# A change to a kernel

A Trainium2 kernel in Tile. Each change is traced through the code before it is run; then its result is given, and at the end why.

## The inputs

From the reference program:

~~~python
kernel_name = 'mk_prb_d1_jaxref_r4_eb16c9'
_drawn_inputs = setup_inputs
def setup_inputs(seed: int=0):
    np.random.seed(seed)
    _w = jnp.asarray
    def _L0_attn_setup():
        import jax, jax.numpy as jnp
        import numpy as np
        D_MODEL = 256
        STATE_DIM = 64
        BATCH = 4
        SEQ_LEN = 1024
        key = jax.random.key(seed)
        k_u, k_B, k_C = jax.random.split(key, 3)
        u = jax.random.normal(k_u, (BATCH, SEQ_LEN, D_MODEL), dtype=jnp.float32)
        log_lambda = jnp.linspace(2.94, 4.6, STATE_DIM, dtype=jnp.float32)
        B_w = jax.random.normal(k_B, (STATE_DIM, D_MODEL), dtype=jnp.float32) / np.sqrt(D_MODEL)
        C_w = jax.random.normal(k_C, (D_MODEL, STATE_DIM), dtype=jnp.float32) / np.sqrt(STATE_DIM)
        D = jnp.ones((D_MODEL,), dtype=jnp.float32)
        return {'u': u, 'log_lambda': log_lambda, 'B_w': B_w, 'C_w': C_w, 'D': D}
    _L0_attn_in = _L0_attn_setup()
    def _L0_ffn_setup():
        import jax, jax.numpy as jnp
        import numpy as np
        B, S, D, E, F = (4, 512, 256, 8, 1024)
        MIN_CAPACITY = 4
        def _make_waff():
            g = D // E
            scale = E / D
            w = np.zeros((E, D), np.float32)
            for i in range(E):
                w[i, i * g:(i + 1) * g] = scale
            return jnp.asarray(w)
        key = jax.random.key(seed)
        ks = jax.random.split(key, 6)
        inputs = jax.random.normal(ks[0], (B, S, D), dtype=jnp.float32)
        W1 = jax.random.normal(ks[1], (E, D, F), dtype=jnp.float32) * (1.0 / np.sqrt(D))
        b1 = jnp.zeros((E, F), dtype=jnp.float32)
        W2 = jax.random.normal(ks[2], (E, F, D), dtype=jnp.float32) * (1.0 / np.sqrt(F))
        b2 = jnp.zeros((E, D), dtype=jnp.float32)
        return {'inputs': inputs, 'waff': _make_waff(), 'W1': W1, 'b1': b1, 'W2': W2, 'b2': b2, 'affinity_threshold': jnp.float32(0.5)}
    _L0_ffn_in = _L0_ffn_setup()
    _d = {'L0_attn_u': _L0_attn_in['u'], 'L0_attn_log_lambda': _L0_attn_in['log_lambda'], 'L0_attn_B_w': _L0_attn_in['B_w'], 'L0_attn_C_w': _L0_attn_in['C_w'], 'L0_attn_D': _L0_attn_in['D'], 'L0_ffn_waff': _L0_ffn_in['waff'], 'L0_ffn_W1': _L0_ffn_in['W1'], 'L0_ffn_b1': _L0_ffn_in['b1'], 'L0_ffn_W2': _L0_ffn_in['W2'], 'L0_ffn_b2': _L0_ffn_in['b2'], 'L0_ffn_affinity_threshold': _L0_ffn_in['affinity_threshold']}
    _x0 = _d['L0_attn_u']
    _d['L0_attn_u'] = jax.random.normal(jax.random.fold_in(jax.random.key(seed), 1), (16, 512, 256), dtype=_x0.dtype)
    del _x0
    return _d
def setup_inputs(seed=0):
    import zlib
    import numpy as np
    out = dict(_drawn_inputs(seed))
    spreads = {'L0_attn_D': (1.0, 0.2), 'L0_ffn_b1': (0.0, 0.302), 'L0_ffn_b2': (0.0, 0.1)}
    factors = {}
    for name, (base, spread) in spreads.items():
        noise = np.random.default_rng([zlib.crc32(name.encode()), seed]).standard_normal(out[name].shape)
        drawn = base * np.exp(spread * noise) if base else spread * noise
        out[name] = jnp.asarray(drawn.astype(out[name].dtype))
    for name, factor in factors.items():
        out[name] = (out[name] * factor).astype(out[name].dtype)
    return out
~~~

## The kernel

This version passes the check below. Parts that the changes do not touch are left out, as marked.

~~~python
from contextlib import ExitStack
import concourse.bass as bass
import concourse.tile as tile
from concourse import mybir
from concourse._compat import with_exitstack
from concourse.masks import make_identity
F32 = mybir.dt.float32
BF16 = mybir.dt.bfloat16
I32 = mybir.dt.int32
AF = mybir.ActivationFunctionType
ALU = mybir.AluOpType
AX = mybir.AxisListType
P = 128
B, S, D = 16, 512, 256
NS = 64
NE = 8
NF = 1024
NC = S // P
NT = B * NC
NTOK = B * S
ND = D // P
NFC = NF // P
HB = B // 2
HT = NT // 2
HTOK = NTOK // 2
PAIR = 2 * P
NP1 = 9
NP2 = (NTOK - NP1 * PAIR) // PAIR
NSING = (NTOK - NP1 * PAIR + NE * (P - 1)) // P - 2 * NP2
NG2 = NP2 + NSING
NSELDOM = 2
NHI1 = 2 * NP1
NHI2 = 2 * NP2 + NSING
WROW = ND * NF + NFC * D + NFC
NST = 4
ROW = NST + D
FAR = 16384.0
BIG = 8192.0
LN_EPS = 1e-5
AFF_EPS = 1e-9
MIN_CAPACITY = 4.0
CH = 8
# ... lines 43 to 58 left out
):
    nc = tc.nc
    PSUM = bass.MemoryType.PSUM
    dram = ctx.enter_context(tc.tile_pool(name="dram", bufs=1, space=bass.MemoryType.DRAM))
    row_d = dram.tile([NTOK, ROW], F32, name="row_d")
    st_d = dram.tile([HTOK, NST], F32, name="st_d")
    z_d = dram.tile([NE, D], F32, name="z_d")
    x_rows = xp.rearrange("q p (k d) -> (q p k) d", d=D)
    const = ctx.enter_context(tc.tile_pool(name="const", bufs=1))
    wpool = ctx.enter_context(tc.tile_pool(name="wpool", bufs=3))
    xsp = ctx.enter_context(tc.tile_pool(name="xs", bufs=3))
    hid = ctx.enter_context(tc.tile_pool(name="hid", bufs=2))
    held = ctx.enter_context(tc.tile_pool(name="held", bufs=NP1))
    ps_x = ctx.enter_context(tc.tile_pool(name="ps_x", bufs=1, space=PSUM))
    ps_h = ctx.enter_context(tc.tile_pool(name="ps_h", bufs=2, space=PSUM))
    ps_o = ctx.enter_context(tc.tile_pool(name="ps_o", bufs=1, space=PSUM))
    ps_f = ctx.enter_context(tc.tile_pool(name="ps_f", bufs=1, space=PSUM))
    ps_m = ctx.enter_context(tc.tile_pool(name="ps_m", bufs=1, space=PSUM))
    front_pools = ExitStack()
    fcon = front_pools.enter_context(tc.tile_pool(name="fcon", bufs=1))
    ident = const.tile([P, P], F32, name="ident")
    make_identity(nc, ident)
    ones = const.tile([P, P], F32, name="ones")
    nc.gpsimd.memset(ones, 1.0)
    wcat = fcon.tile([P, ND, NS + NE], F32, name="wcat")
    cw_sb = fcon.tile([P, D], F32, name="cw_sb")
    d_sb = const.tile([P, D], F32, name="d_sb")
    lam = const.tile([P, 1], F32, name="lam")
    thr_sb = const.tile([P, 1], F32, name="thr_sb")
    b1_sb = const.tile([P, NE, NFC], F32, name="b1_sb")
    b2_sb = const.tile([NE, D], F32, name="b2_sb")
    nc.scalar.dma_start(out=wcat[:, :, :NS], in_=bwT.rearrange("(dc p) n -> p dc n", p=P))
    nc.scalar.dma_start(out=wcat[:, :, NS:], in_=waffT.rearrange("(dc p) e -> p dc e", p=P))
    for h in range(2):
        nc.scalar.dma_start(out=lam[h * NS : (h + 1) * NS, :], in_=log_lambda.unsqueeze(1))
        nc.scalar.dma_start(out=cw_sb[h * NS : (h + 1) * NS, :], in_=cwT)
    nc.scalar.dma_start(out=d_sb, in_=dskip.partition_broadcast(P))
    nc.scalar.dma_start(out=thr_sb, in_=thr.partition_broadcast(P))
    nc.scalar.dma_start(out=b1_sb, in_=b1.rearrange("p (e c) -> p e c", e=NE))
    nc.scalar.dma_start(out=b2_sb, in_=b2)
    def iota(pattern, name, mult=0, base=0, dt=F32):
        t = const.tile([P] + [n for _, n in pattern], dt, name=name)
        nc.gpsimd.iota(t, pattern, base=base, channel_multiplier=mult, allow_small_or_imprecise_dtypes=True)
        return t
    nc.scalar.activation(lam, lam, AF.Exp, scale=-1.0)
    nc.vector.tensor_scalar_add(lam, lam, 1.0)
    nc.vector.reciprocal(lam, lam)
    ones_s = const.tile([P, S], F32, name="ones_s")
    nc.vector.memset(ones_s, 1.0)
    lam_all = fcon.tile([P, S], F32, name="lam_all")
    nc.vector.tensor_scalar(lam_all, ones_s, lam, None, ALU.mult)
    wide = fcon.tile([P, 2, ND, P], F32, name="wide")
    nc.vector.memset(wide, 0.0)
    wmean = fcon.tile([P, NS + NE], F32, name="wmean")
    wn = const.tile([P, NE], F32, name="wn")
    with tc.tile_pool(name="ps_w", bufs=1, space=PSUM) as ps_w:
        pw = ps_w.tile([P, 2, NS + NE], F32, name="pw")
        for dc in range(ND):
            nc.tensor.matmul(out=pw[:, 0, :], lhsT=ones, rhs=wcat[:, dc, :], start=(dc == 0), stop=(dc == ND - 1))
        nc.vector.tensor_scalar(wmean, pw[:, 0, :], -1.0 / D, None, ALU.mult)
        for dc in range(ND):
            nc.vector.tensor_add(wide[:, 0, dc, 0 : NS + NE], wcat[:, dc, :], wmean)
            nc.vector.tensor_add(wide[:, 1, dc, NS : 2 * NS], wcat[:, dc, :NS], wmean[:, :NS])
            nc.vector.tensor_add(wide[:, 1, dc, 0:NE], wcat[:, dc, NS:], wmean[:, NS:])
        wsq = fcon.tile([P, ND, NE], F32, name="wsq")
        nc.vector.tensor_mul(wsq, wcat[:, :, NS:], wcat[:, :, NS:])
        for dc in range(ND):
            nc.tensor.matmul(out=pw[:, 1, :NE], lhsT=ones, rhs=wsq[:, dc, :], start=(dc == 0), stop=(dc == ND - 1))
        wss = const.tile([P, NE], F32, name="wss")
        nc.vector.tensor_copy(wss, pw[:, 1, :NE])
        wr = const.tile([P, NE], F32, name="wr")
# ... lines 130 to 139 left out
    ones_b = const.tile([P, P], BF16, name="ones_b")
    nc.vector.tensor_copy(ones_b, ones)
    tri = const.tile([P, P], BF16, name="tri")
    nc.gpsimd.affine_select(
        out=tri, in_=ones_b, compare_op=ALU.is_gt, fill=0.0, base=0, pattern=[[1, P]], channel_multiplier=-1
    )
    vals = const.tile([P, 2, HT, 2], BF16, name="vals")
    u_i = iota([[1, NC], [NC, 2]], "u_i", mult=2 * NC, dt=I32)
    v_i = iota([[0, 1]], "v_i", mult=1, dt=I32)
    v_t = iota([[HB * NC // 2, 2], [0, NC], [NC, HB // 2], [0, 2]], "v_t", base=1)
    v_f = const.tile([P, 1], F32, name="v_f")
    nc.vector.tensor_single_scalar(u_i, u_i, 255, ALU.bitwise_and)
# ... lines 152 to 154 left out
    vals6 = vals.rearrange("p h (c q s) k -> p h c q s k", c=NC, s=2)
    for hf in range(2):
        nc.vector.tensor_copy(vals6[:, hf, :, :, :, 0], u_i.unsqueeze(2).to_broadcast([P, NC, HB // 2, 2]))
        nc.vector.tensor_scalar(vals6[:, hf, :, :, :, 1], v_t[:, hf], v_f, None, ALU.add)
    mvr = const.tile([P, B, NC, NST], F32, name="mvr")
    eps4 = const.tile([P, 1], F32, name="eps4")
    nc.vector.memset(eps4, 0.25 * LN_EPS)
    half = const.tile([P, 1], F32, name="half")
    nc.vector.memset(half, 0.5)
    one = const.tile([P, 1], F32, name="one")
    nc.vector.memset(one, 1.0)
    numr = const.tile([P, S], F32, name="numr")
    aff = const.tile([P, 2, NC, HB, NE], F32, name="aff")
    disp = const.tile([P, 2, HT, NE], BF16, name="disp")
    rank = const.tile([P, 2, NE, HT], F32, name="rank")
    base1 = const.tile([P, NE], F32, name="base1")
    lo1 = const.tile([P, NT, P], BF16, name="lo1")
    pt1 = const.tile([P, HT, 2, NHI1], BF16, name="pt1")
    lo = const.tile([P, 2, HT], F32, name="lo")
    n1 = const.tile([P, NE], F32, name="n1")
    p1 = const.tile([P, NE], F32, name="p1")
    inv1 = const.tile([P, NHI1], I32, name="inv1")
    out1 = const.tile([P, NHI1], I32, name="out1")
    inv_g = const.tile([P, NHI2], I32, name="inv_g")
    inv_s = const.tile([P, NHI2], I32, name="inv_s")
    gei1 = const.tile([P, NP1], I32, name="gei1")
    gei2 = const.tile([P, NG2], I32, name="gei2")
    singles = const.tile([P, 1], I32, name="singles")
    mslot1 = const.tile([P, NHI1], F32, name="mslot1")
    mslot2 = const.tile([P, NHI2], F32, name="mslot2")
    call = const.tile([P, D], F32, name="call")
    lead = [0.0]
    def pe(work):
        lead[0] += work
    def dve(work):
        lead[0] -= work
    NQ = B // 2
    xts, x4s, burs, hTs, halfs, prss, rows_out = {}, {}, {}, {}, {}, {}, {}
    def load_x(q, x4=None):
        for h in range(2):
            t = x4[h] if x4 else fx.tile([P, NC, D], F32, name="x4", bufs=4)
            nc.sync.dma_start(out=t, in_=xp[q].rearrange("p (h c d) -> p h c d", h=2, c=NC)[:, h])
            x4s[q, h] = t
    def load_xt(q, xt2=None):
        xts[q] = xt2 or fx.tile([P, 2, ND, S], F32, name="xt2", bufs=2)
        nc.sync.dma_start(out=xts[q], in_=xt[q].rearrange("p (h dc s) -> p h dc s", h=2, dc=ND))
    def project(q, parts=(0, 1)):
        if 0 in parts:
            burs[q] = held.tile([P, S], F32, name="bur", tag="y")
        bur = burs[q]
        for h in parts:
            pb = (ps_f, ps_m)[h].tile([P, S], F32, name="pb", tag="fm"[h])
            pe(1.9)
            m = P if h else NS + NE
            for dc in range(ND):
                nc.tensor.matmul(
                    out=pb[:m, :],
                    lhsT=wide[:, h, dc, :m],
                    rhs=xts[q][:, h, dc, :],
                    start=(dc == 0),
                    stop=(dc == ND - 1),
                )
            rows = slice(h * NS, (h + 1) * NS)
            nrow = (1 - h) * NS
            npart = fin.tile([P, S], F32, name="npart", bufs=3)
            nc.scalar.copy(npart[nrow : nrow + NE, :], pb[nrow : nrow + NE, :])
            k = 2 * q + h
            queue = nc.gpsimd if q < NQ // 2 else nc.scalar
            queue.dma_start(out=numr[k * NE : (k + 1) * NE, :], in_=npart[nrow : nrow + NE, :])
            nc.scalar.copy(bur[rows, :], pb[rows, :])
    def moments(q, parts=(0, 1)):
        for h in parts:
            st = fin.tile([P, NC, 6], F32, name="st", bufs=2)
            for c in range(NC):
                nc.vector.bn_stats(out=st[:, c, :], in_=x4s[q, h][:, c, :])
            for c in range(NC):
                nc.vector.bn_aggr(out=mvr[:, 2 * q + h, c, 0:2], in_=st[:, c, :])
            dve(1.8)
    def roots(q):
        r0 = fin.tile([P, 2, NC], F32, name="r0", bufs=4)
        r2 = fin.tile([P, 2, NC], F32, name="r2", bufs=4)
        var = mvr[:, 2 * q : 2 * (q + 1), :, 1]
        nc.vector.tensor_scalar(r2, var, 0.25, 0.25 * LN_EPS, ALU.mult, ALU.add)
        sd = mvr[:, 2 * q : 2 * (q + 1), :, 3]
        if q >= NQ // 2:
            root = half.unsqueeze(1).to_broadcast([P, 2, NC])
            nc.gpsimd.tensor_tensor(r0, r2, root, ALU.pow)
            r3 = fin.tile([P, 2, NC], F32, name="r3", bufs=2)
            nc.gpsimd.tensor_scalar_max(r3, var, 1e-30)
            nc.gpsimd.tensor_tensor(sd, r3, root, ALU.pow)
        else:
            nc.scalar.activation(r0, var, AF.Sqrt, scale=0.25, bias=eps4)
            nc.scalar.activation(sd, var, AF.Sqrt)
        halfs[q] = r0, r2
    def inverses(q):
        r0, r2 = halfs[q]
        r1 = fin.tile([P, 2, NC], F32, name="r1", bufs=2)
        nc.vector.reciprocal(r1, r0)
        nc.vector.tensor_mul(r1, r1, r2)
        nc.vector.tensor_add(r1, r1, r0)
        nc.vector.reciprocal(mvr[:, 2 * q : 2 * (q + 1), :, 2], r1)
        if q < NQ // 2:
            nc.gpsimd.dma_start(
                out=st_d[2 * q * S : 2 * (q + 1) * S, :].rearrange("(p t) k -> p (t k)", p=P),
                in_=mvr[:, 2 * q : 2 * (q + 1), :, :].rearrange("p b c k -> p (b c k)"),
            )
    def scaled(q, bank=None, tag="f"):
        prs = (bank or ps_f).tile([P, NC, P], F32, name="prs", tag=tag)
        pe(1.1)
        for c in range(NC):
            for h in range(2):
                nc.tensor.matmul(
                    out=prs[h * NS : (h + 1) * NS, c, :],
                    lhsT=mvr[:, 2 * q + h, c, 2:3].to_broadcast([P, NS]),
                    rhs=ident,
                    start=True,
                    stop=True,
                )
        prss[q] = prs
    def recur(q):
        dve(2.4)
        nc.vector.tensor_mul(burs[q], burs[q], prss[q].rearrange("n c p -> n (c p)"))
        hT = hTs[q] = fin.tile([P, S], F32, name="hT", bufs=3)
        nc.vector.tensor_tensor_scan(
            out=hT, data0=lam_all, data1=burs[q], initial=0.0, op0=ALU.mult, op1=ALU.add
        )
    def outputs(q, parts=(0, 1)):
        hTc = hTs[q].rearrange("n (c p) -> n c p", c=NC)
        if 0 in parts:
            rows_out[q] = fin.tile([P, 2, NC, ROW], F32, name="yrow", bufs=2)
            nc.scalar.copy(rows_out[q][:, :, :, 0:NST], mvr[:, 2 * q : 2 * (q + 1), :, :])
        for c2 in parts:
            pe(1.5)
            py = [ps_y.tile([P, 2, D], F32, name=f"py{h}") for h in range(2)]
            for k in range(2):
                c = 2 * c2 + k
                for h in range(2):
                    rows = slice(h * NS, (h + 1) * NS)
                    nc.tensor.matmul(
                        out=py[h][:, k, :], lhsT=hTc[rows, c, :], rhs=cw_sb[rows, :], start=True, stop=True
                    )
            for h in range(2):
                nc.scalar.copy(rows_out[q][:, h, 2 * c2 : 2 * c2 + 2, NST:], py[h])
        if 1 in parts:
            nc.scalar.dma_start(
                out=row_d[2 * q * S : 2 * (q + 1) * S, :].rearrange("(p t) d -> p (t d)", p=P),
                in_=rows_out[q].rearrange("p h c d -> p (h c d)"),
            )
    def urgent():
        return tc.high_priority()
    def small(pool, name, n=NE):
        return pool.tile([P, n], F32, name=name)
    def shifted(pool, name, v, add, bits):
        i = pool.tile([P, NE], I32, name=f"{name}_i")
        r = small(pool, name)
        nc.vector.tensor_scalar(i, v, float(add), None, ALU.add)
        nc.vector.tensor_single_scalar(i, i, bits, ALU.logical_shift_right)
        nc.vector.tensor_copy(r, i)
        return r
    def summed(pool, name, v):
        r = small(pool, name)
        nc.vector.tensor_tensor_scan(
            out=r, data0=ones_s[:, :NE], data1=v, initial=0.0, op0=ALU.mult, op1=ALU.add
        )
        return r
    known = {}
    def ranks(hf, rt, banks, tags):
        shape = [P, NC, HB]
        full = [P, HT, NE]
        def stat(k):
            return mvr[:, hf * HB : (hf + 1) * HB, :, k].rearrange("p b c -> p c b")
        xi = rt.tile(shape, F32, name="xi")
        nc.vector.tensor_scalar_max(xi, stat(3), 1e-30)
# ... lines 328 to 332 left out
        den = rt.tile(full, F32, name="den", tag="den")
        nc.vector.tensor_tensor(
            den,
            xi.rearrange("p c b -> p (c b)").unsqueeze(2).to_broadcast(full),
            wn.unsqueeze(1).to_broadcast(full),
            ALU.mult,
        )
        nc.vector.tensor_scalar_add(den, den, AFF_EPS)
        yield 1.2
        nc.vector.reciprocal(den, den)
        yield 1.8
        nc.vector.tensor_tensor(
            den.rearrange("p (c b) e -> p c b e", c=NC),
            den.rearrange("p (c b) e -> p c b e", c=NC),
            stat(2).unsqueeze(3).to_broadcast([P, NC, HB, NE]),
            ALU.mult,
        )
        yield 0.5
        pn = banks[0].tile([P, NC, HB * NE], F32, name="pn", tag=tags[0])
        rows = slice(hf * HB * NE, (hf + 1) * HB * NE)
        numc = numr.rearrange("k (c p) -> k c p", c=NC)
        for c in range(NC):
            nc.tensor.transpose(pn[:, c, :], numc[rows, c, :], ident[rows, rows])
        yield None
        aff3 = aff[:, hf].rearrange("p c b e -> p (c b) e")
        nc.vector.tensor_tensor(aff3, den, pn.rearrange("p c (b e) -> p (c b) e", e=NE), ALU.mult)
        if hf:
            known["affinities"] = True
        best = rt.tile([P, HT], F32, name="best")
        bneg = rt.tile(full, F32, name="bneg", tag="bneg")
        nc.vector.tensor_reduce(best, aff3, AX.X, ALU.max)
        yield 1.0
        e_neg3 = iota_e.unsqueeze(1).to_broadcast(full)
        nc.vector.tensor_tensor(bneg, aff3, best.unsqueeze(2).to_broadcast(full), ALU.is_equal)
        nc.vector.tensor_mul(bneg, bneg, e_neg3)
        yield 1.0
        nc.vector.tensor_reduce(best, bneg, AX.X, ALU.min)
        nc.vector.tensor_tensor(disp[:, hf], best.unsqueeze(2).to_broadcast(full), e_neg3, ALU.is_equal)
        yield 1.0
        yield None
        by_e = disp[:, hf].rearrange("p t e -> p e t")
        pr = banks[1].tile([P, 2, NE, HT], F32, name="pp", tag=tags[1])
        nc.tensor.matmul(out=pr[:, 1], lhsT=ones_b, rhs=by_e, start=True, stop=True)
        nc.tensor.matmul(out=pr[:, 0], lhsT=tri, rhs=by_e, start=True, stop=True)
        yield None
        run = rt.tile([P, NE, HT], F32, name="run")
# ... lines 379 to 386 left out
        ex = rt.tile([P, NE, HT], F32, name="ex")
        nc.vector.tensor_sub(ex, run, pr[:, 1])
        yield 1.2
        first = small(rt, "first")
        count = small(rt, "count")
        nc.vector.tensor_copy(first, ex[:, :, 0])
        nc.vector.tensor_sub(count, run[:, :, HT - 1], first)
        nc.vector.tensor_add(rank[:, hf], ex, pr[:, 0])
        yield 0.9
        return first, count
    def experts_of(rt, tag, g_e, ge_i, ends):
        for g0, n, end in ends:
            ge = rt.tile([P, n, NE], F32, name=f"ge{tag}{g0}")
            nc.vector.tensor_tensor(
                ge,
                end.unsqueeze(1).to_broadcast([P, n, NE]),
                iota_g[:, :n].unsqueeze(2).to_broadcast([P, n, NE]),
                ALU.is_le,
            )
            nc.vector.tensor_reduce(g_e[:, g0 : g0 + n], ge, AX.X, ALU.add)
        nc.vector.tensor_scalar_min(ge_i, g_e, float(NE - 1))
    def halves(rt, tag, slot, n):
        s_i = rt.tile([P, n], I32, name=f"s_i{tag}")
        hi = rt.tile([P, n], F32, name=f"hi{tag}")
        nc.vector.tensor_copy(s_i, slot)
        nc.vector.tensor_single_scalar(s_i, s_i, 7, ALU.logical_shift_right)
        nc.vector.tensor_copy(hi, s_i)
        return hi
    def low_rows_act(hf, t0):
        rows = lo1[:, hf * HT + t0 : hf * HT + t0 + CH, :]
        for t in range(CH):
            nc.scalar.activation(rows[:, t, :], iota_lo, AF.Abs, scale=-1.0, bias=lo[:, hf, t0 + t : t0 + t + 1])
        nc.scalar.activation(rows, rows, AF.Relu, scale=-1.0, bias=one)
    def low_rows(hf, t0):
        nc.vector.tensor_tensor(
            lo1[:, hf * HT + t0 : hf * HT + t0 + CH, :],
            iota_lo.unsqueeze(1).to_broadcast([P, CH, P]),
            lo[:, hf, t0 : t0 + CH].unsqueeze(2).to_broadcast([P, CH, P]),
            ALU.is_equal,
        )
    def tokens(rt, tag, row, row_i, n):
        k_i = rt.tile([P, n], I32, name=f"k_i{tag}")
        p_i = rt.tile([P, n], I32, name=f"p_i{tag}")
        k = rt.tile([P, n], F32, name=f"k{tag}")
        p = rt.tile([P, n], F32, name=f"p{tag}")
# ... lines 432 to 434 left out
        nc.vector.tensor_copy(k, k_i)
        nc.vector.tensor_copy(p, p_i)
        nc.vector.scalar_tensor_tensor(out=k, in0=k, scalar=float(P - 1), in1=row, op0=ALU.mult, op1=ALU.add)
        nc.vector.scalar_tensor_tensor(out=k, in0=p, scalar=-7.0, in1=k, op0=ALU.mult, op1=ALU.add)
        return k
    def first_routing(rt):
        first, count = yield from ranks(0, rt, (ps_h, ps_h), ("ph", "ph"))
        avail = shifted(rt, "avail", count, 0, 8)
        a_end = summed(rt, "a_end", avail)
        room = small(rt, "room")
        before = small(rt, "before")
        nc.vector.tensor_sub(before, a_end, avail)
        nc.vector.tensor_scalar(room, before, -1.0, float(NP1), ALU.mult, ALU.add)
# ... lines 448 to 452 left out
        nc.vector.scalar_tensor_tensor(
            out=off, in0=before, scalar=float(PAIR), in1=first, op0=ALU.mult, op1=ALU.subtract
        )
        nc.vector.tensor_add(lim, before, p1)
        nc.vector.tensor_scalar_mul(lim, lim, float(PAIR))
        shape = [P, NE, HT]
        slot = rt.tile(shape, F32, name="slot1")
        far = rt.tile(shape, F32, name="far1")
# ... lines 461 to 464 left out
        pos = rt.tile([P, HT], F32, name="pos1")
# ... lines 466 to 471 left out
        eq = rt.tile([P, HT, NHI1], BF16, name="eq1")
# ... lines 473 to 477 left out
        )
        for k in range(2):
            nc.vector.tensor_tensor(
                pt1[:, :, k, :], eq, vals[:, 0, :, k].unsqueeze(2).to_broadcast([P, HT, NHI1]), ALU.mult
            )
        pv = ps_o.tile([P, 2, NHI1], F32, name="pv1", tag="po")
        for t0 in range(0, HT, CH):
            if t0 < HT - CH:
                low_rows(0, t0)
            for t in range(t0, t0 + CH):
                nc.tensor.matmul(
                    out=pv.rearrange("p k h -> p (k h)"),
                    lhsT=lo1[:, t, :],
# ... lines 491 to 496 left out
        nc.vector.tensor_tensor(inv1, token, pv[:, 0, :], ALU.add)
        nc.vector.tensor_copy(n1, count)
        nc.vector.tensor_copy(base1, first)
        yield 0.0
    def second_routing(rt, pt2, ps):
        first, count = yield from ranks(1, rt, (ps, ps), ("m", "m"))
        took = small(rt, "took")
        nc.vector.tensor_scalar_mul(took, p1, float(PAIR))
        left = small(rt, "left")
        nc.vector.tensor_add(left, n1, count)
        nc.vector.tensor_sub(left, left, took)
        q_e = shifted(rt, "q_e", left, P - 1, 8)
# ... lines 509 to 545 left out
        nc.vector.tensor_sub(jump, jump, lim)
        offs = [small(rt, f"off2{hf}") for hf in range(2)]
        nc.vector.tensor_sub(took, bound, took)
        nc.vector.tensor_sub(offs[0], took, base1)
        nc.vector.tensor_sub(offs[1], took, first)
        nc.vector.tensor_add(offs[1], offs[1], n1)
        yield 1.8
# ... lines 553 to 555 left out
        pos = rt.tile([P, 2, HT], F32, name="pos2")
        for hf in range(2):
            shape = [P, NE, HT]
            def over(v):
                return v.unsqueeze(2).to_broadcast(shape)
            slot = rt.tile(shape, F32, name="slot2", tag="den")
            far = rt.tile(shape, F32, name="far2", tag="bneg")
            nc.vector.tensor_tensor(slot, rank[:, hf], over(offs[hf]), ALU.add)
            nc.vector.tensor_tensor(far, slot, over(bound), ALU.is_lt)
            yield 0.9
# ... lines 566 to 570 left out
            yield 0.9
            nc.vector.tensor_mul(slot, slot, disp[:, hf].rearrange("p t e -> p e t"))
            nc.vector.tensor_reduce(pos[:, hf], slot.rearrange("p e t -> p t e"), AX.X, ALU.add)
            yield 1.3
        pos2 = pos.rearrange("p h t -> p (h t)")
# ... lines 576 to 581 left out
        pv = ps.tile([P, 2, NHI2], F32, name="pv2", tag="m")
        def numbers(t0):
            for t in range(t0, t0 + CH):
                nc.tensor.matmul(
                    out=pv.rearrange("p k h -> p (k h)"),
                    lhsT=lo1[:, t, :],
                    rhs=pt2[:, t].rearrange("p k h -> p (k h)"),
                    start=(t == 0),
                    stop=(t == NT - 1),
                )
        for t0 in range(0, NT, CH):
            ts = slice(t0, t0 + CH)
            eq = rt.tile([P, CH, NHI2], BF16, name="eq2", tag="mp", bufs=2)
# ... lines 595 to 628 left out
    def bias_shares(zp):
        gb = zp.tile([P, NE * (NFC * NE + 1)], F32, name="gb", bufs=1)
# ... lines 631 to 636 left out
        fold = zp.tile([P, NE], F32, name="fold", bufs=1)
        nc.vector.tensor_add(fold, ident[:, 0:NE], ident[:, 32 : 32 + NE])
        nc.vector.tensor_add(fold, fold, ident[:, 64 : 64 + NE])
        crow = zp.tile([P, D], F32, name="crow", bufs=1)
        nc.vector.memset(crow, 0.0)
        pz = ps_f.tile([P, 2, D], F32, name="pz", tag="f")
        w2 = {}
        def load_w2(i):
            e, c = divmod(4 * i, NFC)
            w2[i] = zp.tile([P, 4, D], F32, name="w2s", bufs=2)
            k = ND * NF + c * D
            nc.sync.dma_start(
                out=w2[i], in_=w[e * P : (e + 1) * P, k : k + 4 * D].rearrange("p (c d) -> p c d", c=4)
            )
        def products(i):
            for c in range(4):
                m = 4 * i + c
                j = m % 3
                e = m // NFC
                nc.tensor.matmul(
                    out=pz[32 * j : 32 * j + NE, 0, :],
                    lhsT=gb[:, m * NE + 0 : (m + 1) * NE],
                    rhs=w2[i][:, c, :],
                    start=(m < 3),
                    stop=(m >= NE * NFC - 3),
                )
        def shares():
            for j in range(3):
                nc.scalar.copy(crow[32 * j : 32 * j + NE, :], pz[32 * j : 32 * j + NE, 0, :])
            pca = ps_f.tile([P, 2, D], F32, name="pca", tag="f")
            nc.tensor.matmul(out=pca[:, 0, :], lhsT=ones, rhs=crow, start=True, stop=False)
            nc.tensor.matmul(out=pca[:, 0, :], lhsT=ones[:NE, :], rhs=b2_sb, start=False, stop=True)
            nc.tensor.matmul(out=pca[:NE, 1, :], lhsT=fold, rhs=crow, start=True, stop=True)
            nc.scalar.copy(call, pca[:, 0, :])
            z8 = zp.tile([NE, D], F32, name="z8", bufs=1)
            nc.scalar.copy(z8, pca[:NE, 1, :])
            nc.scalar.dma_start(out=z_d, in_=z8)
        return load_w2, products, shares
    def behind(transfer, event):
        if event is not None:
            tc.add_manual_dep(
                transfer.ins,
                event.ins.name,
                mybir.DependencyInfo(mybir.DependencyClass.Sync, mybir.DependencyReason.DATA),
                reason="begun where the queues have room",
            )
    def gather(t, src, idx, event=None):
        begun = nc.gpsimd.indirect_dma_start(
            out=t, out_offset=None, in_=src, in_offset=bass.IndirectOffsetOnAxis(ap=idx, axis=0)
        )
        behind(begun, event)
    def expert(g, gei):
        return nc.sync.value_load(gei[0:1, g : g + 1], min_val=0, max_val=NE - 1)
    def weights(e, event=None):
        ws = wpool.tile([P, WROW], F32, name="ws", tag="ws")
        behind(nc.sync.dma_start(out=ws, in_=w[bass.ds(e * P, P), :]), event)
        return ws
    def bias_row(e):
        zb = fp.tile([P, D], F32, name="zb", bufs=3)
        nc.sync.dma_start(out=zb, in_=z_d[bass.ds(e, 1), :].to_broadcast([P, D]))
        return zb
    def turned(xn, n, px_pool):
        px = px_pool.tile([P, ND, PAIR], F32, name="px", tag="px")
        for dc in range(ND):
            for s in range(n):
                nc.tensor.transpose(px[:, dc, s * P : (s + 1) * P], xn[:, s, dc * P : (dc + 1) * P], ident)
        xsT = hid.tile([P, ND, PAIR], F32, name="xsT")
        pe(0.35 * n)
        dve(0.1 + 0.3 * n)
        return xsT, nc.vector.tensor_copy(xsT[:, :, : n * P], px[:, :, : n * P])
    def hidden(ws, xsT, n, po_pool, between):
# ... lines 708 to 711 left out
        hs = hid.tile([P, NFC, PAIR], F32, name="hs", tag="hs")
        for c2 in range(NFC // 2):
            ph = ps_h.tile([P, 2, PAIR], F32, name="ph", tag="ph")
# ... lines 715 to 730 left out
        po = po_pool.tile([P, 2, D], F32, name="po", tag="po")
# ... lines 732 to 744 left out
    def rows_of(src_x, src_row, inv, k0, n, events, stats_only=False):
        if stats_only:
            xs = xsp.tile([P, 2, D], F32, name="xs")
            yr = xsp.tile([P, 2, NST], F32, name="st")
        else:
            xs = fp.tile([P, 2, D], F32, name="sums", bufs=7)
            yr = fp.tile([P, 2, ROW], F32, name="yr", bufs=4)
        def get(what):
            for s in range(n):
                k = slice(k0 + s, k0 + s + 1)
                event = events[what] if s == 0 else None
                if what == 0:
                    gather(xs[:, s, :], src_x, inv[:, k], event)
                elif stats_only:
                    gather(yr[:, s, :], st_d, inv[:, k], event)
                else:
                    gather(yr[:, s, :], src_row, inv[:, k], event)
        return xs, yr, get
    def normal(xs, st, n):
        xn = xsp.tile([P, 2, D], F32, name="xn", bufs=2)
        dve(0.45 * n)
        for s in range(n):
            event = nc.vector.tensor_scalar(
                xn[:, s, :], xs[:, s, :], st[:, s, 0:1], st[:, s, 2:3], ALU.subtract, ALU.mult
            )
        return xn, event
    def rests(xs, yr, xn, n):
        v = fp.tile([P, 2, D], F32, name="v", tag="v")
        dve(0.2 + 1.2 * n)
        def over(t):
            return t.unsqueeze(1).to_broadcast([P, n, D])
        r = xs[:, :n, :]
        nc.vector.tensor_add(r, r, yr[:, :n, NST:])
        nc.vector.tensor_tensor(v[:, :n, :], xn[:, :n, :], over(d_sb), ALU.mult)
        nc.vector.tensor_add(r, r, v[:, :n, :])
        nc.vector.tensor_tensor(r, r, over(call), ALU.add)
    def finish(zb, y, r, inv, mslot, k0, n):
        v = fp.tile([P, 2, D], F32, name="w", tag="v")
# ... lines 783 to 801 left out
    def capacity(mk):
        while "affinities" not in known:
            yield None
        affc = mk.tile([P, NC, P], F32, name="affc", tag="affc")
# ... lines 806 to 814 left out
        pa = ps_f.tile([P, S], F32, name="pa", tag="f")
        for c in range(NC):
            nc.tensor.transpose(pa[:, c * P : (c + 1) * P], affc[:, c, :], ident)
        row = known["row"] = mk.tile([P, S], F32, name="row")
# ... lines 819 to 821 left out
        pm = ps_f.tile([P, 1], F32, name="pm", tag="f")
# ... lines 823 to 832 left out
        cap_i = mk.tile([P, 1], I32, name="cap_i")
# ... lines 834 to 837 left out
        above = small(mk, "above", 1)
# ... lines 839 to 843 left out
    def capacity_mask(mk, pt2):
# ... lines 845 to 847 left out
        junk = mk.tile([P, S], F32, name="junk")
        cnt = mk.tile([P, 1], F32, name="cnt")
        plus = mk.tile([P, 1], F32, name="plus")
        sgn = mk.tile([P, 1], F32, name="sgn")
        kth = mk.tile([P, 1], F32, name="kth")
        tmp1 = mk.tile([P, 1], F32, name="tmp1")
# ... lines 854 to 862 left out
        srow = mk.tile([P, S], F32, name="srow", tag="srow")
        nc.vector.tensor_scalar(srow, row, sgn, None, ALU.mult)
        found = mk.tile([P, 1], I32, name="found")
        cand = mk.tile([P, 1], I32, name="cand")
        take = mk.tile([P, 1], I32, name="take")
# ... lines 868 to 877 left out
        least = mk.tile([P, 1], F32, name="least")
        nc.vector.tensor_mul(least, found.bitcast(F32), sgn)
        sel = mk.tile([P, S], F32, name="sel")
# ... lines 881 to 883 left out
        tie = mk.tile([P, S], F32, name="tie", tag="affc")
# ... lines 885 to 899 left out
        ps_s = ps_m.tile([P, S], F32, name="ps_s", tag="m")
# ... lines 901 to 904 left out
        own = mk.tile([P, 2, NC, HB * NE], F32, name="own", tag="srow")
# ... lines 906 to 912 left out
        mtok = mk.tile([P, NT], F32, name="mtok")
        nc.vector.tensor_reduce(mtok, own.rearrange("p h c (b e) -> p (h c b) e", e=NE), AX.X, ALU.add)
        yield 0.8
        for tag, pt, nt, nhi, mslot in (("1", pt1, HT, NHI1, mslot1), ("2", pt2, NT, NHI2, mslot2)):
            pk = ps_m.tile([P, nhi], F32, name=f"pk{tag}", tag="m")
            def held_back(t0, mp):
                for t in range(t0, t0 + CH):
                    nc.tensor.matmul(
                        out=pk, lhsT=lo1[:, t, :], rhs=mp[:, t - t0, :], start=(t == 0), stop=(t == nt - 1)
                    )
            mps = {}
            for t0 in range(0, nt, CH):
                ts = slice(t0, t0 + CH)
                mp = mps[t0] = mk.tile([P, CH, nhi], BF16, name="mp", tag="mp", bufs=2)
                nc.vector.tensor_tensor(
# ... lines 928 to 937 left out
    PE, DVE, ACT, POOL, SP = (e.engine for e in (nc.tensor, nc.vector, nc.scalar, nc.gpsimd, nc.sync))
    HQ = NQ // 2
# ... lines 940 to 947 left out
    AHEAD = 3
    EARLY = 4
    wss, rows, xns, xsTs, zbs, held_y = {}, {}, {}, {}, {}, {}
    events = {}
    def span(i):
        g = order[i] - NP1
        return (2 * i, 2) if g < 0 else (2 * g, 2) if g < NP2 else (NP2 + g, 1)
    def gathered(i, what, event):
        if i >= steps:
            return
        if what == 0:
            two = [None, None]
            if i < NP1:
                rows[i] = (*rows_of(x_rows, row_d[:HTOK, :], inv1, *span(i), two, stats_only=True), two)
            else:
                rows[i] = (*rows_of(x_rows, row_d, inv_g, *span(i), two), two)
        rows[i][3][what] = event
        rows[i][2](what)
    def normed(i):
        if i < steps:
            with urgent():
                xns[i], events[i, "xn"] = normal(*rows[i][:2], span(i)[1])
    def summed_up(i):
        if NP1 <= i < steps:
            rests(*rows[i][:2], xns[i], span(i)[1])
    def turn(i, pool):
        if i < steps:
            with urgent():
                xsTs[i], events[i, "xsT"] = turned(xns[i], span(i)[1], pool)
    def fetched(i, event=None):
        if i < NP1:
            wss[i] = weights(expert(i, gei1), event)
        elif i < steps:
            wss[i] = weights(expert(order[i] - NP1, gei2), event)
    def keep(i, po):
        held_y[i] = held.tile([P, 2, D], F32, name="y", tag="y")
        nc.scalar.copy(held_y[i], po)
    dealt = []
    def fill():
        waiting = []
        while lead[0] > 0 and len(waiting) < len(dealt):
            for work in dealt:
                if work not in waiting:
                    break
            done = next(work, "end")
            if done == "end":
                dealt.remove(work)
            elif done is None:
                waiting.append(work)
            else:
                dve(done)
        lead[0] = min(lead[0], 0.0)
    def drained():
        while dealt:
            lead[0] = 1.0
            fill()
    front_x = ExitStack()
    with front_pools:
        fin = front_pools.enter_context(tc.tile_pool(name="fin", bufs=2))
        ps_y = front_pools.enter_context(tc.tile_pool(name="ps_y", bufs=1, space=PSUM))
        with tc.manual_schedule(engines={PE, DVE, ACT, POOL, SP}):
            fx = front_x.enter_context(tc.tile_pool(name="fx", bufs=2, side="right"))
            rt1 = front_x.enter_context(tc.tile_pool(name="rt1", bufs=1, side="right"))
            early = [wpool.tile([P, WROW], F32, name="early", tag="ws") for j in range(2)]
            x_late = wpool.tile([P, WROW], F32, name="x_late", tag="ws")
            def quarter(t, k):
                return t[:, k * NC * D : (k + 1) * NC * D].rearrange("p (c d) -> p c d", c=NC)
            for q in range(HQ):
                n = 2 * ND * S
                load_x(q)
                load_xt(
                    q,
                    early[q // 2][:, q % 2 * n : (q % 2 + 1) * n].rearrange("p (h dc s) -> p h dc s", h=2, dc=ND),
                )
            for q in range(HQ, HQ + 2):
                load_x(q)
                load_xt(q)
            xt_late = [hid.tile([P, 2, ND, S], F32, name="xt_late", tag="hs") for j in range(2)]
            load_x(HQ + 2, [quarter(x_late, k) for k in (0, 1)])
            load_xt(HQ + 2, xt_late[0])
            moments(0)
            roots(0)
            project(0)
            moments(1)
            roots(1)
            inverses(0)
            project(1)
            scaled(0)
            moments(2)
            roots(2)
            inverses(1)
            recur(0)
            project(2)
            moments(3)
            roots(3)
            inverses(2)
            inverses(3)
            project(3)
            outputs(0)
            routing = first_routing(rt1)
            for meanwhile in (
                lambda: None,
                lambda: project(HQ, (0,)),
                lambda: (project(HQ, (1,)), scaled(1, ps_x, "px"), project(HQ + 1)),
            ):
                while next(routing) is not None:
                    pass
                meanwhile()
            for _ in routing:
                pass
            fetched(0)
            load_x(HQ + 3, [quarter(x_late, k) for k in (2, 3)])
            load_xt(HQ + 3, xt_late[1])
            gathered(0, 0, None)
            gathered(0, 1, None)
            recur(1)
            scaled(2, ps_h, "ph")
            scaled(3, ps_h, "ph")
            recur(2)
            recur(3)
            project(HQ + 2)
            moments(HQ, (0,))
            normed(0)
            turn(0, ps_x)
            fetched(1, events[0, "xn"])
            gathered(1, 0, events[0, "xn"])
            gathered(1, 1, events[0, "xsT"])
            moments(HQ, (1,))
            roots(HQ)
            normed(1)
            moments(HQ + 1)
            lead[0] = 0.0
            left_out = {
                (0, 0): [(1, 0)],
                (0, 1): [(1, 1)],
                (0, 2): [(2, 0)],
                (0, 3): [(2, 1)],
# ... lines 1085 to 1099 left out
            for i in range(EARLY):
                def between(stage, event):
                    if i == 0 and stage in (1, 3):
                        gathered(2, stage // 2, event)
                    if stage in ((4, 5) if i == 0 else (1, 3)):
                        gathered(i + AHEAD, int(stage in (3, 5)), event)
                    if stage == (3 if i == 0 else 1):
                        turn(i + 1, ps_x)
                    for q, part in left_out.get((i, stage), ()):
                        if part is None:
                            scaled(q)
                            recur(q)
                        else:
                            outputs(q, (part,))
                    if i == 0 and stage == 2:
                        roots(HQ + 1)
                    if i == 0 and stage == 5:
                        project(HQ + 3)
                po = hidden(wss[i], xsTs[i], 2, ps_o, between)
                fetched(i + 2)
                keep(i, po)
                if i == 0:
                    moments(HQ + 2)
                    roots(HQ + 2)
                    moments(HQ + 3)
                    roots(HQ + 3)
                    normed(2)
                    for q in range(HQ, HQ + 4):
                        inverses(q)
                    front_x.close()
                    mk = ctx.enter_context(tc.tile_pool(name="mk", bufs=1, side="right", reuse_waits="tile"))
                    pt2 = mk.tile([P, NT, 2, NHI2], BF16, name="pt2")
                    dealt += [capacity(mk), second_routing(mk, pt2, ps_m), capacity_mask(mk, pt2)]
                else:
                    normed(i + 2)
    with (
        tc.tile_pool(name="fp", bufs=2, reuse_waits="tile") as fp,
        tc.tile_pool(name="ps_x2", bufs=1, space=PSUM) as ps_x2,
        tc.tile_pool(name="ps_o2", bufs=1, space=PSUM) as ps_o2,
    ):
        pieces = NE * NFC // 4
        NW = 4
        held_rows = {}
        with tc.manual_schedule(engines={PE, DVE, POOL, SP}):
# ... lines 1144 to 1146 left out
            for i in range(EARLY, steps):
                j, turn_of = divmod(i - NP1 - 1, 3)
                if not 0 <= j < NP1:
                    turn_of = None
                if i == NP1:
# ... lines 1152 to 1156 left out
                if i > NP1:
                    finish(zbs[i - 1], po, rows[i - 1][0], inv_s, mslot2, *span(i - 1))
                n = span(i)[1]
                def between(stage, event):
                    if stage == 1:
                        gathered(i + AHEAD, 0, event)
                        turn(i + 1, (ps_x, ps_x2)[i % 2])
                    if stage == 3:
                        gathered(i + AHEAD, 1, event)
# ... lines 1166 to 1170 left out
                    if stage in (0, 2, 4, 5) and k < pieces:
                        products(k)
                        pe(1.1)
                        if k + 2 < pieces:
                            load_w2(k + 2)
                po = hidden(wss[i], xsTs[i], n, (ps_o, ps_o2)[i % 2], between)
                fetched(i + 2)
                if NW * (i + 1 - EARLY) == pieces:
# ... lines 1179 to 1208 left out
def kernel(**inputs):
# ... lines 1210 to 1212 left out
    def flat(name):
        return _np.asarray(inputs[name])
# ... lines 1215 to 1233 left out
    for name, a in given.items():
        a = _np.ascontiguousarray(a)
        arrays[f"in_{name}_dram"] = a
        args.append(
            nc.dram_tensor(f"in_{name}_dram", a.shape, mybir.dt.from_np(a.dtype), kind="ExternalInput").ap()
        )
    out = nc.dram_tensor("out_0_dram", (NTOK, D), F32, kind="ExternalOutput").ap()
# ... lines 1241 to 1245 left out
~~~

## The check

Each version is built for the chip and then run in the instruction-level simulator with its race detector on. The run must end, and the outputs must be finite and agree with the reference within bounds. A version can fail by a data race, a semaphore race, a deadlock, NaN or inf, wrong values, a read of memory that it has not written, or a refusal by the build. The simulator fills memory that was never written with NaN and refuses most reads of bytes that still belong to an earlier tile. Tile gives a tile its slot at its first write; tiles of one tag take their slots in the order in which the code first writes them, while other ready work may be reordered; a deadlock over slots is found when the kernel is built.

## Change 1, to the kernel above

~~~diff
--- before.py
+++ after.py
@@ -189,6 +189,7 @@
     def dve(work):
         lead[0] -= work
     NQ = B // 2
+    known, nparts = {}, {}
     xts, x4s, burs, hTs, halfs, prss, rows_out = {}, {}, {}, {}, {}, {}, {}
     def load_x(q, x4=None):
         for h in range(2):
@@ -216,12 +217,24 @@
                 )
             rows = slice(h * NS, (h + 1) * NS)
             nrow = (1 - h) * NS
-            npart = fin.tile([P, S], F32, name="npart", bufs=3)
+            if h == parts[0]:
+                nparts[q] = fin.tile([P, S], F32, name="npart", bufs=3)
+            npart = nparts[q]
             nc.scalar.copy(npart[nrow : nrow + NE, :], pb[nrow : nrow + NE, :])
             k = 2 * q + h
-            queue = nc.gpsimd if q < NQ // 2 else nc.scalar
-            queue.dma_start(out=numr[k * NE : (k + 1) * NE, :], in_=npart[nrow : nrow + NE, :])
+            if q >= NQ // 2:
+                nc.scalar.dma_start(out=numr[k * NE : (k + 1) * NE, :], in_=npart[nrow : nrow + NE, :])
             nc.scalar.copy(bur[rows, :], pb[rows, :])
+    def products_of(q):
+        if "pn" not in known:
+            known["pn"] = ps_h.tile([P, NC, HB * NE], F32, name="pn", tag="ph")
+        for h in range(2):
+            rows = slice((1 - h) * NS, (1 - h) * NS + NE)
+            k = 2 * q + h
+            for c in range(NC):
+                nc.tensor.transpose(
+                    known["pn"][:, c, k * NE : (k + 1) * NE], nparts[q][rows, c * P : (c + 1) * P], ident[rows, rows]
+                )
     def moments(q, parts=(0, 1)):
         for h in parts:
             st = fin.tile([P, NC, 6], F32, name="st", bufs=2)
@@ -317,7 +330,6 @@
             out=r, data0=ones_s[:, :NE], data1=v, initial=0.0, op0=ALU.mult, op1=ALU.add
         )
         return r
-    known = {}
     def ranks(hf, rt, banks, tags):
         shape = [P, NC, HB]
         full = [P, HT, NE]
@@ -348,11 +360,14 @@
             ALU.mult,
         )
         yield 0.5
-        pn = banks[0].tile([P, NC, HB * NE], F32, name="pn", tag=tags[0])
-        rows = slice(hf * HB * NE, (hf + 1) * HB * NE)
-        numc = numr.rearrange("k (c p) -> k c p", c=NC)
-        for c in range(NC):
-            nc.tensor.transpose(pn[:, c, :], numc[rows, c, :], ident[rows, rows])
+        if hf:
+            pn = banks[0].tile([P, NC, HB * NE], F32, name="pn", tag=tags[0])
+            rows = slice(hf * HB * NE, (hf + 1) * HB * NE)
+            numc = numr.rearrange("k (c p) -> k c p", c=NC)
+            for c in range(NC):
+                nc.tensor.transpose(pn[:, c, :], numc[rows, c, :], ident[rows, rows])
+        else:
+            pn = known["pn"]
         yield None
         aff3 = aff[:, hf].rearrange("p c b e -> p (c b) e")
         nc.vector.tensor_tensor(aff3, den, pn.rearrange("p c (b e) -> p (c b) e", e=NE), ALU.mult)
@@ -1012,13 +1027,13 @@
             x_late = wpool.tile([P, WROW], F32, name="x_late", tag="ws")
             def quarter(t, k):
                 return t[:, k * NC * D : (k + 1) * NC * D].rearrange("p (c d) -> p c d", c=NC)
-            for q in range(HQ):
-                n = 2 * ND * S
-                load_x(q)
-                load_xt(
-                    q,
-                    early[q // 2][:, q % 2 * n : (q % 2 + 1) * n].rearrange("p (h dc s) -> p h dc s", h=2, dc=ND),
-                )
+            n = 2 * ND * S
+            for what, q in ((0, 0), (1, 0), (0, 1), (0, 2), (1, 1), (0, 3), (1, 2), (1, 3)):
+                if what == 0:
+                    load_x(q)
+                else:
+                    view = early[q // 2][:, q % 2 * n : (q % 2 + 1) * n]
+                    load_xt(q, view.rearrange("p (h dc s) -> p h dc s", h=2, dc=ND))
             for q in range(HQ, HQ + 2):
                 load_x(q)
                 load_xt(q)
@@ -1031,24 +1046,29 @@
             moments(1)
             roots(1)
             inverses(0)
-            project(1)
-            scaled(0)
             moments(2)
             roots(2)
             inverses(1)
-            recur(0)
-            project(2)
+            project(1, (0,))
+            products_of(0)
+            project(1, (1,))
+            scaled(0)
             moments(3)
             roots(3)
             inverses(2)
             inverses(3)
-            project(3)
-            outputs(0)
+            project(2, (0,))
+            products_of(1)
+            project(2, (1,))
+            project(3, (0,))
+            products_of(2)
+            project(3, (1,))
+            products_of(3)
             routing = first_routing(rt1)
             for meanwhile in (
+                lambda: project(HQ, (0,)),
                 lambda: None,
-                lambda: project(HQ, (0,)),
-                lambda: (project(HQ, (1,)), scaled(1, ps_x, "px"), project(HQ + 1)),
+                lambda: (project(HQ, (1,)), recur(0), outputs(0), project(HQ + 1), scaled(1, ps_x, "px")),
             ):
                 while next(routing) is not None:
                     pass
@@ -1069,13 +1089,13 @@
             moments(HQ, (0,))
             normed(0)
             turn(0, ps_x)
-            fetched(1, events[0, "xn"])
             gathered(1, 0, events[0, "xn"])
             gathered(1, 1, events[0, "xsT"])
+            fetched(1, events[0, "xsT"])
             moments(HQ, (1,))
             roots(HQ)
+            moments(HQ + 1)
             normed(1)
-            moments(HQ + 1)
             lead[0] = 0.0
             left_out = {
                 (0, 0): [(1, 0)],
~~~

### Trace

1. The diff, hunk by hunk.
 - `known, nparts = {}, {}` is created earlier, beside `xts`.
 - In `project`, `npart` (pool `fin`, 3 slots) becomes `nparts[q]`, made when `h == parts[0]`. The DMA into `numr` stays only for `q >= NQ // 2`.
 - New `products_of(q)`: eight transposes from `nparts[q]` into `known["pn"]` (pool `ps_h`, tag `ph`, 2 slots).
 - The later `known = {}` goes.
 - `ranks` takes `known["pn"]` for `hf == 0`.
 - The loads of x and xt for q 0..3 are reordered.
 - The front sequence is reordered: `project(1)` to `project(3)` are split into parts, `scaled(0)` follows `project(1, (1,))`, and `recur(0)` and `outputs(0)` move into the third `meanwhile`.
 - `fetched(1, ...)` moves behind the gathers and waits on `xsT`. `moments(HQ + 1)` and `normed(1)` swap.

2. Names. `known` is now bound once, before `products_of`, `ranks` and `capacity`. Removing the second binding keeps the `pn` entry, and "affinities" and "row" use other keys. This closes.

3. Loads. The pairs are (0,0),(1,0),(0,1),(0,2),(1,1),(0,3),(1,2),(1,3). Each of q 0..3 occurs once with `what` 0 and once with 1. `n` = 2·2·512 = 2048, so q = 3 takes `early[1][:, 2048:4096]`, as before. `x4` has 4 slots in `fx`, two per q: q = 2 reuses q 0's slots after `moments(0)`, and q = 3 reuses q 1's after `moments(1)`. On SP, x of q = 2 now stands before xt of q = 1. `moments(0)` needs only x of q = 0, so that wait is met. Closed.

4. Size and bank of `pn`. [128, 4, 64] fp32 is 1024 bytes per partition, one bank. Columns k·8..k·8+8 for k = 0..7 fill all 64 of each c, in the order b·8+e that `ranks` expects for the first half. `ranks(0)` takes its `pp` tile (2·8·32·4 = 2048 bytes) from the second `ph` slot. That order is sound.

5. Who writes the rows that `products_of` reads? For q = 0, `project(0)` has parts (0, 1). At h = 0, `parts[0]` is 0 and a tile is made, and rows 64..71 are written. At h = 1 the same tile gets rows 0..7. `products_of(0)` reads 64..71 and 0..7, both written.
 For q = 1, `project(1, (0,))` makes tile A and writes A[64:72]. Then `project(1, (1,))` has `parts[0] == 1`, so h = 1 also meets `h == parts[0]`. A second tile B replaces `nparts[1]`, and only B[0:8] is written. `products_of(1)` at h = 0 takes `rows = slice(64, 72)` of B. No line writes those rows of B. With three slots used as q0, A, B, the third slot has had no earlier `npart`. The same happens for q = 2 and q = 3. This is a certain unwritten or stale read, if the kernel reaches the simulator.

6. Row tiles in `products_of`. At h = 0 the operands start at partition 64 with K = 8; at h = 1 they start at partition 0. Both write all 128 partitions of the one `pn` bank, back to back on TensorE. The Trainium skill's PSUM page states that two TensorE writes from different row tiles into one bank × quadrant can collide, and queue order alone does not prevent it. `outputs` avoids this with separate `py0` and `py1`. Nothing printed separates the fourth transpose from the fifth. This is a second fault, again one of the run.

7. Slots of `ps_f`, tag `f`, bufs=1. The sequence of first writes is:
 - `project(1, (0,))`: `pb`, released when the two scalar copies have read it.
 - `scaled(0)`: `prs`, that is `prss[0]`.
 - `project(2, (0,))`: `pb` again, in the same single slot.
 `prss[0]` is read only by `nc.vector.tensor_mul(burs[q], burs[q], prss[q]...)` in `recur(0)`. The slot is therefore free only after `recur(0)` on VectorE. Formerly `recur(0)` stood between `scaled(0)` and `project(2)`. Where does it stand now?

8. `recur(0)` is in the third `meanwhile`. Before each `meanwhile`, `while next(routing) is not None` drives `first_routing` up to a `yield None`. In `ranks`, the first comes after `pn = known["pn"]`, the second before the `pr` matmuls, and the third after them. Between the first and second, VectorE gets `nc.vector.tensor_tensor(aff3, den, pn...)`, which reads `pn` and therefore waits for every transpose into it, those of `products_of(3)` included.
 On TensorE, `products_of(3)` comes after `project(2, (0,))`. All of it is inside `tc.manual_schedule(engines={PE, DVE, ACT, POOL, SP})`, which by its name and the engines passed keeps both streams in written order.

9. The cycle in full:
 - PE: the first matmul of `project(2, (0,))` waits for the slot of `prss[0]`.
 - That slot waits for `recur(0)` on VectorE.
 - `recur(0)` stands behind the `aff3` multiply on VectorE.
 - That multiply waits for `products_of(3)` on PE.
 - `products_of(3)` stands behind `project(2, (0,))` on PE.
 Could another slot break it? `ps_f` has one, and `tag="fm"[h]` gives `f` for h = 0. The `ps_x` bank passed to `scaled` is used only for q = 1. Could left-out lines of `first_routing` or `ranks` matter? They cannot remove the printed `pn` read before the third `yield None`. Only free reordering of VectorE would lift `recur(0)`, and the manual schedule stands against that.

10. Remaining places. `outputs(0)` follows `recur(0)` in the third `meanwhile`, so its `hT` exists. `project(HQ, (0,))` and `(1,)` make two `npart` tiles, but each has its own DMA of just its written rows, so these are sound. `fetched(1, events[0, "xsT"])` uses an event that `turn(0, ps_x)` has already set. The `normed(1)` swap needs rows gathered above it, and these are present.

11. Weighing. Three faults stand: the slot cycle over `ps_f`, the unwritten rows 64..71 of `nparts[1..3]`, and the two row tiles in one `pn` bank. The slot cycle depends on the fixed order of PE and VectorE, and would be met while the build assigns slots, before any instruction runs. The other two need the run. The expected first failure is therefore the deadlock, with the unwritten read the next most likely if the schedule escapes it.

Verdict before the run: it deadlocks (chance of passing: 2 in 100).

### Result

The version deadlocked.

~~~text
DeadlockException: Deadlock detected!
Tile pb_424 (needed by I-425, InstMatmult from kernel.py::211) is waiting for a slot of tag 'f' of pool 'ps_f' (bufs=1); all of that tag's slots are held by prs_379.
If the tiles on a line above must be live at the same time, raise bufs= for their tag or give some of them another tag.
  line 1261, in kernel: with tile.TileContext(nc) as tc:
~~~

## Trying a fix

Steps 7 to 9 found it: `pb_424`, needed by I-425 at line 211, is a later `pb`; `prs_379` is `prss[0]`, held until `recur(0)`. A free bank for `scaled(0)` keeps the new order. Steps 5 and 6 also need repair.

~~~diff
--- before.py
+++ after.py
@@ -218,5 +218,5 @@
             rows = slice(h * NS, (h + 1) * NS)
             nrow = (1 - h) * NS
-            if h == parts[0]:
+            if h == 0:
                 nparts[q] = fin.tile([P, S], F32, name="npart", bufs=3)
             npart = nparts[q]
@@ -228,11 +228,13 @@
     def products_of(q):
         if "pn" not in known:
-            known["pn"] = ps_h.tile([P, NC, HB * NE], F32, name="pn", tag="ph")
+            known["pn"] = [
+                pool.tile([P, NC, HB * NE // 2], F32, name=f"pn{h}", tag=tag)
+                for h, (pool, tag) in enumerate(((ps_h, "ph"), (ps_o, "po")))
+            ]
         for h in range(2):
             rows = slice((1 - h) * NS, (1 - h) * NS + NE)
-            k = 2 * q + h
             for c in range(NC):
                 nc.tensor.transpose(
-                    known["pn"][:, c, k * NE : (k + 1) * NE], nparts[q][rows, c * P : (c + 1) * P], ident[rows, rows]
+                    known["pn"][h][:, c, q * NE : (q + 1) * NE], nparts[q][rows, c * P : (c + 1) * P], ident[rows, rows]
                 )
     def moments(q, parts=(0, 1)):
@@ -371,5 +373,14 @@
         yield None
         aff3 = aff[:, hf].rearrange("p c b e -> p (c b) e")
-        nc.vector.tensor_tensor(aff3, den, pn.rearrange("p c (b e) -> p (c b) e", e=NE), ALU.mult)
+        if hf:
+            nc.vector.tensor_tensor(aff3, den, pn.rearrange("p c (b e) -> p (c b) e", e=NE), ALU.mult)
+        else:
+            for h in range(2):
+                nc.vector.tensor_tensor(
+                    aff3.rearrange("p (t s) e -> p t s e", s=2)[:, :, h, :],
+                    den.rearrange("p (t s) e -> p t s e", s=2)[:, :, h, :],
+                    pn[h].rearrange("p c (q e) -> p (c q) e", e=NE),
+                    ALU.mult,
+                )
         if hf:
             known["affinities"] = True
@@ -1053,5 +1064,5 @@
             products_of(0)
             project(1, (1,))
-            scaled(0)
+            scaled(0, ps_x, "px")
             moments(3)
             roots(3)
~~~

`scaled(0)` leaves tag `f`, and `recur(0)` frees `px` before `scaled(1)` asks for it. One `npart` per q holds both row groups. Each row tile gets its own bank, and `pv1` asks for `po` only after the `aff3` multiplies. The eight PSUM banks stay eight. The risks are the split views, whose index t = 4c + q matches both sides, and a left-out user of `numr` or `ps_o`. Both look small. Chance of passing: 83 in 100.

The patched version passed the check.

The pass confirms that the cycle is gone and that the three repairs fit together; it was simulated, not run on a chip. Moving `scaled(0)` cures the deadlock. No run tested the one `npart` per q or the two `pn` banks alone, so neither is proven. The patch gives up the single `pn` bank, splits the `aff3` multiply of the first half in two, and occupies `px` and `po` earlier. Calling `recur(0)` before `project(2, (0,))` would also break the cycle, but undoes that move of the change.

## Why change 1 failed

A slot of a tag stays taken until the last use of its tile has run. Tag `f` has one slot, and the message shows `prs_379` holding it. Under the manual schedule that last use must not stand behind work that needs the slot's next tile. Before the change `recur(0)` was called before `project(2)`, so the slot was free in time.

On a chip. The build stops while the instructions are being ordered, so no program exists and nothing reaches a chip.

The trace in hindsight. Steps 7 to 9 decided it and hold. Step 9 leaned on the partly left-out `first_routing` and `ranks` only for what they might add; the printed `pn` read suffices. The result settles the doubt about free reordering of VectorE.

Two further faults were named, in steps 5 and 6, and the build stopped before either could show. The patched version mends both, with the tile made under `if h == 0:` and a `pn{h}` tile for each row tile. Its pass does not show what the check would have said of either one left in place.

To carry over. When the last use of a tile is moved later under a manual schedule, find the first write of the tile that takes its slot next, and follow the written order of the engines involved to see whether the moved use can run before it.
